# A change to a kernel

A Trainium2 kernel in raw Bass. Each change is traced through the code before it is run; then its result is given, and at the end why.

## The inputs

The reference program's inputs, by name, type and shape:

~~~text
L0_attn_x: float32 [16, 256, 128]
L0_attn_a_log: float32 [128, 16]
L0_attn_b: float32 [128, 16]
L0_attn_c: float32 [128, 16]
L0_attn_dt_w: float32 [128, 128]
L0_attn_dt_b: float32 [128]
L0_attn_conv_w: float32 [128, 1, 3]
L0_attn_conv_b: float32 [128]
L0_ffn_ln_g: float32 [128]
L0_ffn_ln_b: float32 [128]
L0_ffn_Wq: float32 [128, 1024]
L0_ffn_Wk: float32 [128, 1024]
L0_ffn_Wv: float32 [128, 1024]
L0_ffn_q_scale: float32 [16, 1, 64]
L0_ffn_k_scale: float32 [16, 1, 64]
L0_ffn_Wo: float32 [1024, 128]
L0_ffn_gate_w: float32 [128, 8]
L0_ffn_gate_b: float32 [8]
L0_ffn_w1: float32 [8, 128, 512]
L0_ffn_b1: float32 [8, 512]
L0_ffn_w2: float32 [8, 512, 128]
L0_ffn_b2: float32 [8, 128]
~~~

## The kernel

This version passes the check below. Parts that the changes do not touch are left out, as marked.

~~~python
from contextlib import ExitStack
import numpy as np
import concourse.bass as bass
from concourse import mybir
from concourse.alu_op_type import AluOpType as ALU
F32 = mybir.dt.float32
F16 = mybir.dt.float16
BF16 = mybir.dt.bfloat16
ACT = mybir.ActivationFunctionType
AX = mybir.AxisListType
NSEQ, SEQ, D = 16, 256, 128
P = 128
T = SEQ // P
H, DH = 16, 64
NP = H // 2
HD = H * DH
NE, FF = 8, 512
FC = FF // P
DS = 16
NJ = 4 * T
NL = NP
VW = DH + 2
WS = 64.0
LN_EPS, L2_EPS = 1e-5, 1e-12
QK_SCALE = 10.0
DT_MIN, DT_MAX = 0.001, 0.1
MASKED = -1e9
LAST = NSEQ - 1
KG = 14
KN = 8
KO, KOA = 17, 2
KE = 9
KC = 5
KT = T * 16
def build(nc, x, a_log, b, c, dt_w, dt_b, conv_w, conv_b, ln_g, ln_b, Wq, Wk, Wv, q_scale, k_scale,
          Wo, gate_w, gate_b, w1, b1, w2, b2, out):
    ctx = ExitStack()
    with ctx:
        def sb(name, shape, dt=F32):
            return ctx.enter_context(nc.sbuf_tensor(name, shape, dt))
        def sem(name):
            return ctx.enter_context(nc.semaphore(name))
        ident = sb("ident", [P, P])
        identb = sb("identb", [P, P], BF16)
        mask = sb("mask", [P, P])
        maskb = sb("maskb", [P, P], BF16)
        sel = sb("sel", [P, 8, P], BF16)
        wh = sb("wh", [P, 3 * HD], F16)
        wl = sb("wl", [P, 3 * HD], F16)
        w1h = sb("w1h", [P, NE * FF], F16)
        w1l = sb("w1l", [P, NE * FF], F16)
        w2s = sb("w2s", [P, NE * FC, D])
        wos = sb("wos", [P, HD // P, D])
        qsr = sb("qsr", [NP, P])
        ksr = sb("ksr", [NP, P])
        wcr = sb("wcr", [NP, P])
        wcol = sb("wcol", [P, NP])
        dtw = sb("dtw", [P, D])
        dtwT = sb("dtwT", [P, D])
        b1r = sb("b1r", [NE * FC, P])
        b1c = sb("b1c", [P, NE * FC])
        cols = sb("cols", [P, 8])
        lng, lnb, dtb, cb = (cols[:, n:n + 1] for n in range(4))
        half_dtb = sb("half_dtb", [P, 1])
        grow = sb("grow", [P, D])
        brow = sb("brow", [P, D])
        gbrow = sb("gbrow", [P, NE])
        gws = sb("gws", [P, NE])
# ... lines 69 to 98 left out
        nr = sb("nr", [P, NJ * 8])
        QTh = sb("QTh", [P, NP, SEQ], F16)
        QTl = sb("QTl", [P, NP, SEQ], F16)
        KTh = sb("KTh", [P, NP, SEQ], F16)
        KTl = sb("KTl", [P, NP, SEQ], F16)
        Kh = sb("Kh", [P, T, HD], F16)
        Kl = sb("Kl", [P, T, HD], F16)
        Vx = sb("Vx", [P, T, H, VW])
        mxn = sb("mxn", [P, T, 2, P])
        mT = sb("mT", [P, 2, SEQ], BF16)
        P32 = sb("P32", [P, 3, 2, 2 * SEQ])
        rr = sb("rr", [P, 2, 2 * T])
        On = sb("On", [P, 2, T, 2 * DH])
        OT = sb("OT", [P, NP, SEQ])
        ost = sb("ost", [P, T, 6])
# ... lines 114 to 154 left out
        S2 = ctx.enter_context(nc.psum_tensor("S2", [P, 2, 512], F32))
        O2 = ctx.enter_context(nc.psum_tensor("O2", [P, 2, 512], F32))
        O = [O2[:, n, :] for n in range(2)]
        J = [ctx.enter_context(nc.psum_tensor(f"J{n}", [P, 512], F32)) for n in range(2)]
        U2 = ctx.enter_context(nc.psum_tensor("U2", [P, 2, 512], F32))
        U = [U2[:, n, :] for n in range(2)]
# ... lines 161 to 185 left out
        def tiles(ap):
            return ap.rearrange("(t p) d -> p t d", p=P)
        def bodies(prologue, body, tail):
            prologue()
            for i in range(NSEQ):
                body(i, older=i >= 2, old=i >= 1, new=i < LAST, newer=i < LAST - 1)
            tail()
        def from_one(eng, semaphore, value):
            if not isinstance(value, int) or value > 0:
                eng.wait_ge(semaphore, value)
        def chunk(t, kind, half):
            return 4 * half + 2 * t + kind
        def v_bank(s, j):
            return (J if s > 0 else U)[j % 2]
        def max_bank(s, p):
            return O2 if s == 0 and p % 2 == 1 else S2
        def gates_of(s):
            return gate_last if s == LAST else gate
        def sum_of(s):
            return acc_last if s == LAST else acc
        def split_h2(s):
            return (hTh, hTl) if s == LAST else (h2h, h2l)
        def score_bank(p):
            return U2 if p % 2 == 1 else S2
        def z2_bank(s):
            return J[0][:, 0:SEQ] if s == LAST else S2[:, 0, 0:SEQ]
        def logits_bank(s):
            return J[0][:, SEQ:SEQ + T * NE] if s == LAST else S2[:, 1, 0:T * NE]
        def gate_bank(s):
            return J[1] if s == LAST else O[1]
        def y_bank(s):
            return S2[:, 1, 0:SEQ] if s == LAST else O[0][:, 0:SEQ]
        def turned(s, n):
            return n + 1 if s == 0 else NL + (s - 1) * (NP // 2) + n // 2 + 1
        def keys(s, quarter):
            return (s - 1) * (NP // 2) + quarter + 1
        def turn_bank(s, n):
            return J[n % 2] if s == 0 else J[n // 2 % 2]
        def step_bank(s):
            return U[1][:, 0:SEQ] if s == 0 else J[1][:, 0:SEQ]
        TURN_AT = {0: 0, 1: 2, 3: 4, 4: 6}
        MAX_AT = {1 + p: (p,) for p in range(NP)}
# ... lines 228 to 230 left out
            def load_x(s):
                if not isinstance(s, int) or s > 0:
                    sp.wait_ge(g_vec, (s - 1) * KG + 10)
                sp.dma_start(xin[:, :, :], tiles(x[s])).then_inc(x_loaded, 16)
            def load_xres(s):
                if not isinstance(s, int) or s > 0:
                    sp.wait_ge(xb_done, s)
                sp.dma_start(xres[:, :, :], tiles(x[s])).then_inc(xres_loaded, 16)
            def store_out(s):
                sp.wait_ge(e_vec, (s + 1) * KE)
                sp.dma_start(tiles(out[s]), fin[:, :, :]).then_inc(fin_free, 16)
            def turn_keys(s, quarter, low):
                if quarter == 0 and not low:
                    sp.wait_ge(st_ready, s * NP)
                if low:
                    sp.wait_ge(k_lo, keys(s, quarter))
                else:
                    sp.wait_ge(k_hi, (s - 1) * (NP // 2) + quarter + 1)
                src, dst, done = ((Kl, KTl, kt_low) if low else (Kh, KTh, kt_high))
                for p in (2 * quarter, 2 * quarter + 1):
                    for t in range(T):
                        sp.dma_start_transpose(dst[:, p, t * P:(t + 1) * P], src[:, t, p * P:(p + 1) * P]
                                               ).then_inc(done[p], 16)
            def load_w1(half):
                if half == 1:
                    sp.wait_ge(w1_low, W1PARTS)
                e0 = half * NE // 2
                sp.dma_start(W132.rearrange("p (e f) -> p e f", e=NE // 2),
                             w1[e0:e0 + NE // 2].rearrange("e p f -> p e f")).then_inc(d_w1, 16)
# ... lines 260 to 277 left out
            def body(i, older, old, new, newer):
                if not old:
                    load_x(2)
                if not old:
                    load_w1(1)
                if old:
                    load_xres(i)
                if older:
                    store_out(i - 2)
                if new:
                    for quarter in range(NP // 2):
                        turn_keys(i + 1, quarter, False)
                    if newer and i + 3 <= LAST:
                        load_x(i + 3)
                    for quarter in range(NP // 2):
                        turn_keys(i + 1, quarter, True)
            def tail():
                store_out(LAST - 1)
                store_out(LAST)
                sp.wait_ge(fin_free, 16 * (NSEQ + 1))
            bodies(prologue, body, tail)
        @block.tensor
        def _(pe):
            mm, tr = nc.tensor.matmul, nc.tensor.transpose
            def turn(s):
                pe.wait_ge(g_vec, s * KG + 10)
                if not isinstance(s, int) or s > 0:
                    pe.wait_ge(t_lo, turned(s - 1, 6 if s == 1 else 4))
                if s == 1:
                    pe.wait_ge(mt_done, 1)
                for t in range(T):
                    tr(J[0][:, t * P:(t + 1) * P], xn[:, t, :], ident[:, :])
                for t in range(T):
                    last = tr(J[0][:, SEQ + t * P:SEQ + (t + 1) * P], z[:, t, :], ident[:, :])
                last.then_inc(g_tr, 1)
            def split(dst, t, w0, ready):
                hi, lo = hTh[:, t * P:(t + 1) * P], hTl[:, t * P:(t + 1) * P]
                mm(dst, hi, wh[:, w0:w0 + 512], start=True, stop=False)
                mm(dst, lo, wh[:, w0:w0 + 512], start=False, stop=False)
                mm(dst, hi, wl[:, w0:w0 + 512], start=False, stop=True).then_inc(ready, 1)
            def project(s, j):
                if j == 0:
                    pe.wait_ge(g_vec, (s + 1) * KG)
                if j < 2:
                    from_one(pe, mt_done, 2 * s - 1 + j)
                else:
                    pe.wait_ge(qk_raw, s * NJ + j - 1)
                half, rest = divmod(j, 4)
                t, kind = divmod(rest, 2)
                split(J[j % 2][:, :], t, (2 * kind + half) * 512, qk_ready)
            def project_v(s, j):
                if j >= 2:
                    pe.wait_ge(v_done, s * 2 * T + j - 1)
                    if s == 0 and j == 3:
                        pe.wait_ge(tanh_done, 1)
                elif s > 0:
                    pe.wait_ge(qk_raw, (s + 1) * NJ - 1 + j)
                t, w = divmod(j, 2)
                split(v_bank(s, j)[:, :], t, 2 * HD + w * 512, v_ready)
            def turn_qk(s, n):
# ... lines 338 to 348 left out
                for a in range(2):
                    c0 = ((2 * quarter + a) % 4) * P
                    for t in range(T):
                        last = tr(turn_bank(s, n)[:, (a * T + t) * P:(a * T + t + 1) * P],
                                  raw[:, chunk(t, kind, half), c0:c0 + P], ident[:, :])
                last.then_inc(t_ready, 1)
            def scores_for_max(s, p):
                if s == 0:
                    pe.wait_ge(t_hi, 2 * (p // 2) + 2)
                else:
                    pe.wait_ge(t_hi, turned(s, 2 * (p // 2)))
                    pe.wait_ge(kt_high[p], s * KT)
                if p == 0:
                    from_one(pe, ex_done, s * NP)
                    from_one(pe, wo_copied, s)
                elif s == 0:
                    from_one(pe, mx_done, 2 * (p - 1))
                else:
                    pe.wait_ge(mx_done, s * 2 * NP + 2 * p)
                bank = max_bank(s, p)
                for t in range(T):
                    for a in range(2):
                        r = slice(a * DH, (a + 1) * DH)
                        mm(bank[:, a, t * P:(2 * t + 1) * P], QTh[r, p, t * P:(t + 1) * P],
                           KTh[r, p, 0:(t + 1) * P], start=True, stop=False, skip_group_check=True)
                for a in range(2):
                    for c0 in (0, 2 * P):
                        last = mm(bank[:, a, c0:c0 + P], identb[:, :], maskb[:, :], start=False, stop=True,
                                  skip_group_check=True)
                last.then_inc(m_ready, 1)
            def turn_max(s, g):
                pe.wait_ge(mx_done, s * 2 * NP + NP * (g + 1))
                if g == 0:
                    if s == 0:
                        pe.wait_ge(t_lo, NL - 1)
                    elif s < LAST:
                        pe.wait_ge(g_vec, (s + 1) * KG + 12)
                    else:
                        pe.wait_ge(t_lo, turned(s, 4))
                else:
                    pe.wait_ge(tanh_done, s + 1)
                for t in range(T):
                    last = tr(J[g][:, t * P:(t + 1) * P],
                              mxn[:, t, g, :], ident[:, :])
                last.then_inc(mt_ready, 1)
            def scores(s, p):
                if p == 0:
                    pe.wait_ge(t_lo, turned(s, NL - 1))
                    pe.wait_ge(mx_done, (s + 1) * 2 * NP)
                    pe.wait_ge(mt_done, 2 * s + 1)
                elif p == 1:
# ... lines 400 to 409 left out
                if p == NP // 2:
                    pe.wait_ge(mt_done, 2 * s + 2)
                g, hh = divmod(2 * p, 8)
                for kb in range(T):
                    for n in range(4):
                        for a in range(2):
                            r, q = slice(a * DH, (a + 1) * DH), slice(kb * P, SEQ)
                            keys = (sel[r, hh + a, :], KTh[r, p, kb * P:(kb + 1) * P],
                                    KTh[r, p, kb * P:(kb + 1) * P], KTl[r, p, kb * P:(kb + 1) * P])[n]
                            queries = (mT[r, g, q], QTh[r, p, q], QTl[r, p, q], QTh[r, p, q])[n]
                            last = mm(score_bank(p)[:, a, kb * SEQ:kb * P + SEQ], keys, queries,
                                      start=(n == 0), stop=(n == 3), skip_group_check=True)
                last.then_inc(st_ready, 1)
            def weigh(s, p, before):
                pe.wait_ge(sel_done, s * NP + p + 1)
# ... lines 425 to 431 left out
                for t in range(T):
                    for a in range(2):
                        dst = O[p % 2][:, (2 * t + a) * VW:(2 * t + a + 1) * VW]
                        for kb in range(t + 1):
                            c0 = kb * SEQ + (t - kb) * P
                            last = mm(dst, P32[:, p % 3, a, c0:c0 + P], Vx[:, kb, 2 * p + a, :],
                                      start=(kb == 0), stop=(kb == t))
                last.then_inc(pv_done, 1)
            def turn_o(s, p):
                pe.wait_ge(on_done, s * NP + p + 1)
                for t in range(T):
                    last = tr(O[p % 2][:, t * P:(t + 1) * P], On[:, p % 2, t, :], ident[:, :])
                last.then_inc(ot_ready, 1)
            def output(s):
                pe.wait_ge(ot_done, (s + 1) * NP)
                pe.wait_ge(ex_done, (s + 1) * NP)
                for t in range(T):
                    for m in range(HD // P):
                        last = mm(S2[:, 0, t * P:(t + 1) * P], OT[:, m, t * P:(t + 1) * P],
                                  wos[:, m, :], start=(m == 0), stop=(m == HD // P - 1))
                last.then_inc(wo_ready, 1)
            def turn_y(s):
                pe.wait_ge(y_done, (s + 1) * DS)
                if s < LAST:
                    from_one(pe, acc_done, (s * NE - 1) * T)
                for t in range(T):
                    last = tr(y_bank(s)[:, t * P:(t + 1) * P], y[:, s % 2, t * P:(t + 1) * P], ident[:, :])
                last.then_inc(y_tr, 1)
            def turn_z2(s):
                pe.wait_ge(o_vec, s * KO + 7)
                if s < LAST:
                    pe.wait_ge(ex_done, (s + 1) * NP + 3)
                else:
                    pe.wait_ge(mt_done, 2 * s + 1)
                for t in range(T):
                    last = tr(z2_bank(s)[:, t * P:(t + 1) * P], z2[:, t, :], ident[:, :])
                last.then_inc(o_tr, 1)
            def gate_logits(s):
                pe.wait_ge(o_vec, s * KO + 8)
                if s < LAST:
                    pe.wait_ge(ex_done, (s + 1) * NP + 5)
                for t in range(T):
                    last = mm(logits_bank(s)[:, t * NE:(t + 1) * NE], h2T[:, t * P:(t + 1) * P], gws[:, :],
                              start=True, stop=True)
                last.then_inc(o_gate, 1)
            def turn_gate(s, weighed):
                pe.wait_ge(o_vec, s * KO + 15)
                if s < LAST:
                    pe.wait_ge(ot_done, weighed)
                else:
                    pe.wait_ge(mt_done, 2 * s + 2)
                for t in range(T):
                    last = tr(gate_bank(s)[:, t * P:(t + 1) * P], gates_of(s)[:, t, :], ident[:, :])
                last.then_inc(o_gT, 1)
            def gated_b2(s):
                pe.wait_ge(o_vec, s * KO + 16)
                for t in range(T):
                    last = mm(gate_bank(s)[:, SEQ + t * P:SEQ + (t + 1) * P], gateT[0:NE, t * P:(t + 1) * P], b2s[:, :],
                              start=True, stop=True)
                last.then_inc(o_b2, 1)
            def expert_up(s, e):
                hi, lo = split_h2(s)
                for q in (2 * e, 2 * e + 1):
# ... lines 495 to 502 left out
                    for m in range(2):
# ... lines 504 to 507 left out
                        last = mm(dst, w1l[:, f:f + P], hi[:, :], start=False, stop=True)
                    last.then_inc(w1_ready, 1)
            def expert_down(s, e, weighed):
                pe.wait_ge(gelu_done, s * NE * FC + FC * (e + 1))
# ... lines 512 to 519 left out
                for t in range(T):
                    for m in range(FC):
                        last = mm(O[e % 2][:, t * P:(t + 1) * P], hid[:, e % 2, m, t * P:(t + 1) * P],
                                  w2s[:, e * FC + m, :], start=(m == 0), stop=(m == FC - 1))
                last.then_inc(w2_ready, 1)
            def step_sizes(s):
                pe.wait_ge(c_vec, s * KC + 3)
                if s == 0:
                    pe.wait_ge(v_done, 2)
                else:
                    pe.wait_ge(t_lo, turned(s, NL - 1))
                mm(step_bank(s), dtwT[:, :], xf[:, :], start=True, stop=True).then_inc(dt_ready, 1)
            def prologue():
                pe.wait_ge(const_vec, 3)
# ... lines 534 to 563 left out
            def body(i, older, old, new, newer):
                for k in range(NP + 2):
                    if k < NP and k % 2 == 0:
                        scores(i, k)
                        scores(i, k + 1)
                    if old and k == 3:
                        turn_z2(i - 1)
                    if old and k == 5:
                        gate_logits(i - 1)
                    if old and k == 0:
                        turn_y(i - 1)
                    if k == 0:
                        turn_max(i, 1)
                    if new and k < NP:
                        project(i + 1, k)
                    if new and k >= NP:
                        project_v(i + 1, 2 * (k - NP))
                    if 1 <= k <= NP:
                        weigh(i, k - 1, older)
                    if k >= 2:
                        turn_o(i, k - 2)
                    if new and k >= NP:
                        project_v(i + 1, 2 * (k - NP) + 1)
                    if old and k == 9:
                        if not older:
                            pe.wait_ge(w1_low, 2 * W1PARTS)
                        expert_up(i - 1, 0)
                for m in range(NE + 2):
                    if new and m in TURN_AT:
                        turn_qk(i + 1, TURN_AT[m])
                    if m == 0:
                        output(i)
                    if old and m == 1:
                        turn_gate(i - 1, (i + 1) * NP)
                    if new:
                        for p in MAX_AT.get(m, ()):
                            scores_for_max(i + 1, p)
                    if old and 1 <= m < NE:
                        expert_up(i - 1, m)
                    if old and m == 1:
                        gated_b2(i - 1)
                    if not new and m == 4:
                        turn_z2(i)
                    if not new and m == 5:
                        gate_logits(i)
                    if not new and m == 8:
                        turn_gate(i, 0)
                        expert_up(i, 0)
                    if new and m == 8:
                        turn_max(i + 1, 0)
                    if old and 1 <= m <= NE:
                        expert_down(i - 1, m - 1, (i + 1) * NP)
                    if not new and m == 8:
                        gated_b2(i)
                    if newer and m == 6:
                        turn(i + 2)
                    if new and m == 7:
                        step_sizes(i + 1)
            def tail():
                for e in range(1, NE + 1):
                    if e < NE:
                        expert_up(LAST, e)
                    expert_down(LAST, e - 1, 0)
                    if e == 2:
                        turn_y(LAST)
            bodies(prologue, body, tail)
        @block.scalar
        def _(act):
            fn = nc.scalar.activation
            def with_exp_and_ln():
                nc.scalar.preload_act_table_set("natural_log_exp_and_others")
            def with_gelu_and_tanh():
                nc.scalar.preload_act_table_set("gelu_apprx_tanh_and_others")
            def inverse_root(semaphore, at, src, ln, dst, eps):
                fn(ln, src, ACT.Ln, bias=eps).then_inc(semaphore, 1)
                act.wait_ge(semaphore, at + 1)
                fn(dst, ln, ACT.Exp, scale=-0.5).then_inc(semaphore, 1)
            def copy_raw(s, j):
                act.wait_ge(qk_ready, s * NJ + j + 1)
                if s >= 2 and j % 2 == 1:
                    act.wait_ge(k_lo, keys(s - 1, NP // 2 - 1))
                fn(raw[:, j, :], J[j % 2][:, :], ACT.Copy)
                from_one(act, qk_sum, s * NJ + j - 1)
                fn(sq[:, j % 2, :], J[j % 2][:, :], ACT.Square).then_inc(qk_raw, 1)
            def norm_qk(s, half):
                h = slice(half * NJ * 4, (half + 1) * NJ * 4)
                act.wait_ge(qk_sum, s * NJ + (half + 1) * NJ // 2)
                inverse_root(n_act, s * 4 + half * 2, ssq[:, h], nln[:, h], ny[:, h], eps_l2[:, :])
            def copy_v(s, j):
                t, w = divmod(j, 2)
                act.wait_ge(v_ready, s * 2 * T + j + 1)
                if j == 0:
                    from_one(act, pv_done, s * NP)
                fn(Vx[:, t, w * 8:(w + 1) * 8, 0:DH], v_bank(s, j)[:, :].rearrange("p (h d) -> p h d", d=DH),
                   ACT.Copy, scale=1.0 / WS).then_inc(v_done, 1)
            def high(s, n):
# ... lines 660 to 674 left out
                else:
                    act.wait_ge(t_ready, turned(s, n))
                    fn(KTh[:, p:p + 2, :].rearrange("p a q -> p (a q)"), J[n % 2][:, :], ACT.Copy).then_inc(t_hi, 1)
            def copy_max(s, g):
                act.wait_ge(mt_ready, 2 * s + g + 1)
                fn(mT[:, g, :], J[g][:, 0:SEQ], ACT.Copy).then_inc(mt_done, 1)
            def split_w1(half):
                act.wait_ge(d_w1, 16 * (half + 1))
                fn(w1h[:, half * W1COLS:(half + 1) * W1COLS], W132, ACT.Copy, scale=WS).then_inc(w1_high, 1)
            def copy_output(s):
                act.wait_ge(wo_ready, s + 1)
                from_one(act, o_tr, s)
                fn(z2[:, :, :].rearrange("p t d -> p (t d)"), S2[:, 0, 0:SEQ], ACT.Copy).then_inc(wo_copied, 1)
            def gate_exps(s):
                act.wait_ge(o_vec, s * KO + 12)
                for t in range(T):
                    fn(ge[:, t, :], gl[:, t, :], ACT.Exp, bias=gm[:, t:t + 1], accum_out=gs[:, t:t + 1]
                       ).then_inc(o_act, 1)
            def exps(s, p):
                act.wait_ge(st_ready, s * NP + p + 1)
                from_one(act, pv_done, s * NP + p - 2)
                fn(P32[:, p % 3, :, 0:SEQ + P], score_bank(p)[:, :, 0:SEQ + P], ACT.Exp).then_inc(ex_done, 1)
            def copy_ot(s, p):
                act.wait_ge(ot_ready, s * NP + p + 1)
                if p == 0:
                    from_one(act, wo_ready, s)
                fn(OT[:, p, :], O[p % 2][:, 0:SEQ], ACT.Copy).then_inc(ot_done, 1)
            def decay(s, d):
                if d == 0:
                    act.wait_ge(c_vec, s * KC + 5)
                fn(aexp[:, d, :], dt[:, :], ACT.Exp, scale=negA[:, d:d + 1]).then_inc(a_done, 1)
            def step_tanh(s):
                act.wait_ge(dt_ready, s + 1)
                fn(th[:, :], step_bank(s), ACT.Tanh, bias=half_dtb[:, :], scale=0.5
                   ).then_inc(tanh_done, 1)
            def gelus(s, e, parts=(0, 1)):
                for q in (2 * e + part for part in parts):
                    act.wait_ge(w1_ready, s * NE * 2 + q + 1)
                    if q % 2 == 0 and e >= 2:
                        act.wait_ge(w2_ready, s * NE + e - 1)
                    for m in range(2):
                        f = 2 * q + m
                        fn(hid[:, e % 2, f % FC, :], U[q % 2][:, m * SEQ:(m + 1) * SEQ],
                           ACT.Gelu_apprx_tanh, bias=b1c[:, f:f + 1], scale=1.0 / WS).then_inc(gelu_done, 1)
# ... lines 719 to 833 left out
            def tail():
                for e in range(NE):
                    gelus(LAST, e)
            bodies(prologue, body, tail)
        @block.gpsimd
        def _(pool):
            def root_g(s):
                pool.wait_ge(g_vec, s * KG + 6)
                nc.gpsimd.tensor_tensor(gr[:, :, :].rearrange("p a t -> p (a t)"), gve[:, :, :].rearrange(
                    "p a t -> p (a t)"), minus_half[:, :], ALU.pow).then_inc(g_root, 1)
            def root_o(s):
                pool.wait_ge(o_vec, s * KO + 5)
                nc.gpsimd.tensor_tensor(orr[:, :], ove[:, :], minus_half[:, 0:T], ALU.pow).then_inc(o_root, 1)
            def root_e(s):
                pool.wait_ge(e_vec, s * KE + 5)
                nc.gpsimd.tensor_tensor(er[:, :], eve[:, :], minus_half[:, 0:T], ALU.pow).then_inc(e_root, 1)
            def units(s, half, n):
                kind, t = divmod(n, 2)
                pool.wait_ge(n_vec, s * KN + (half + 1) * KN // 2)
                j = chunk(t, kind, half)
                group = raw[:, j, :].rearrange("p (h d) -> p h d", d=DH)
                nc.gpsimd.tensor_tensor(
                    group, group, nr[:, j * 8:(j + 1) * 8].unsqueeze(2).broadcast_to([P, 8, DH]),
                    ALU.mult).then_inc(unit, 1)
            def keys_low(s, quarter):
                p = 2 * quarter
                half, c0 = quarter // 2, quarter % 2 * 2 * P
                pool.wait_ge(k_hi, keys(s, quarter))
                from_one(pool, kt_low[p], (s - 1) * KT)
                from_one(pool, kt_low[p + 1], (s - 1) * KT)
                nc.gpsimd.tensor_tensor(
                    Kl[:, :, p * P:(p + 2) * P], raw[:, 4 * half + 1:4 * half + 4:2, c0:c0 + 2 * P],
                    Kh[:, :, p * P:(p + 2) * P], ALU.subtract).then_inc(k_lo, 1)
            def select(s, p):
                pool.wait_ge(ex_done, s * NP + p + 1)
                diagonal = P32[:, p % 3, :, :].rearrange("p a (n q) -> p (a n) q", q=SEQ)[:, :, 0:P]
                nc.gpsimd.affine_select(out=diagonal, in_=diagonal, compare_op=ALU.is_ge, fill=0.0, base=0,
                                        pattern=[[0, 4], [1, P]], channel_multiplier=-1
                                        ).then_inc(sel_done, 1)
            def x_bias(s):
                pool.wait_ge(xres_loaded, 16 * (s + 1))
                from_one(pool, xy_done, s)
                nc.gpsimd.tensor_tensor(xb[:, :, :], xres[:, :, :],
                                        brow[:, :].unsqueeze(1).broadcast_to([P, T, D]), ALU.add
                                        ).then_inc(xb_done, 1)
            def prologue():
                nc.gpsimd.memset(minus_half[:, :], -0.5).then_inc(n_const, 1)
                nc.gpsimd.memset(ident[:, :], 0.0).then_inc(const_pool, 1)
                nc.gpsimd.memset(mask[:, :], 0.0).then_inc(const_pool, 1)
                nc.gpsimd.memset(sel32, 0.0).then_inc(const_pool, 1)
                pool.wait_ge(const_pool, 2)
# ... lines 885 to 903 left out
            def body(i, older, old, new, newer):
                for k in range(NP + 1):
                    if k < NP:
                        select(i, k)
                    if old and k == 0:
                        root_o(i - 1)
                    if older and k == 0:
                        root_e(i - 2)
                    if newer and k == 4:
                        root_g(i + 2)
                    if new and k in (6, 7):
                        units(i + 1, 0, 2 * k - 12)
                        units(i + 1, 0, 2 * k - 11)
                if new:
                    for n in (2, 3, 0, 1):
                        units(i + 1, 1, n)
                    x_bias(i)
                    for quarter in range(NP // 2):
                        keys_low(i + 1, quarter)
            def tail():
                x_bias(LAST)
                root_o(LAST)
                root_e(LAST - 1)
                root_e(LAST)
            bodies(prologue, body, tail)
        @block.vector
        def _(dve):
            V = nc.vector
            def stats(semaphore, src, st6):
                for t in range(T):
                    V.bn_stats(st6[:, t, :], src(t)).then_inc(semaphore, 1)
            def aggregate(semaphore, done, st6, mv):
                dve.wait_ge(semaphore, done)
                V.memset(pad[:, :], 0.0)
                for t in range(T):
                    V.bn_aggr(mv[:, t, :], st6[:, t, :]).then_inc(semaphore, 1)
            def normalise(semaphore, done, dst, src, mv, r):
                dve.wait_ge(semaphore, done)
                for t in range(T):
                    V.tensor_scalar(dst[:, t, :], src(t), mv[:, t, 0:1], r[:, t:t + 1],
                                    ALU.subtract, ALU.mult).then_inc(semaphore, 1)
            def g_step(s, n):
                at = s * KG
                if n == 0:
                    dve.wait_ge(x_loaded, 16 * (s + 1))
                    stats(g_vec, lambda t: xin[:, t, :], gst)
                elif n == 1:
                    aggregate(g_vec, at + 2, gst, gmv)
                elif n == 2:
                    dve.wait_ge(g_vec, at + 4)
                    V.tensor_scalar(gve[:, 0, :], gmv[:, :, 1], LN_EPS, None, ALU.add).then_inc(g_vec, 1)
                    V.tensor_scalar(gve[:, 1, :], gmv[:, :, 1], 1.0 + LN_EPS, LN_EPS * LN_EPS, ALU.mult, ALU.add
                                    ).then_inc(g_vec, 1)
                elif n == 6:
                    from_one(dve, g_tr, s)
                    dve.wait_ge(g_root, s + 1)
                    normalise(g_vec, at + 6, xn, lambda t: xin[:, t, :], gmv, gr[:, 0, :])
                    normalise(g_vec, at + 6, z, lambda t: xin[:, t, :], gmv, gr[:, 1, :])
                elif n == 7:
                    dve.wait_ge(g_tr, s + 1)
                    from_one(dve, c_vec, (s - 1) * KC + 3)
                    V.tensor_copy(xnT[:, 1:SEQ + 1], J[0][:, 0:SEQ]).then_inc(g_vec, 1)
                    V.tensor_scalar(hT[:, :], J[0][:, SEQ:2 * SEQ], lng, lnb, ALU.mult, ALU.add
                                    ).then_inc(g_vec, 1)
                elif n == 8:
                    dve.wait_ge(g_vec, at + 12)
                    V.tensor_copy(hTh[:, :], hT[:, :]).then_inc(g_vec, 1)
                else:
                    dve.wait_ge(g_vec, at + 13)
                    V.tensor_tensor(hTl[:, :], hT[:, :], hTh[:, :], ALU.subtract).then_inc(g_vec, 1)
            def qk_sums(s, j):
                dve.wait_ge(qk_raw, s * NJ + j + 1)
                V.tensor_reduce(ssq[:, j * 8:(j + 1) * 8], sq[:, j % 2, :].rearrange("p (h d) -> p h d", d=DH),
                                AX.X, ALU.add).then_inc(qk_sum, 1)
            def norm_step(s, half, n):
                at = s * KN + half * KN // 2
                h = slice(half * NJ * 4, (half + 1) * NJ * 4)
                if n == 0:
                    dve.wait_ge(qk_sum, s * NJ + (half + 1) * NJ // 2)
                    V.tensor_scalar(nve[:, h], ssq[:, h], L2_EPS * WS * WS, None, ALU.add).then_inc(n_vec, 1)
                elif n == 1:
                    dve.wait_ge(n_act, s * 4 + half * 2 + 2)
# ... lines 986 to 991 left out
                else:
                    dve.wait_ge(n_vec, at + 3)
                    V.scalar_tensor_tensor(nr[:, h], nw[:, h], 1.5, ny[:, h], ALU.add, ALU.mult
                                           ).then_inc(n_vec, 1)
            def units(s, half, n):
                kind, t = divmod(n, 2)
                dve.wait_ge(n_vec, s * KN + (half + 1) * KN // 2)
                j = chunk(t, kind, half)
                group = raw[:, j, :].rearrange("p (h d) -> p h d", d=DH)
                V.tensor_tensor(group, group, nr[:, j * 8:(j + 1) * 8].unsqueeze(2).broadcast_to([P, 8, DH]),
                                ALU.mult).then_inc(unit, 1)
            def low(s, n):
                quarter, kind = divmod(n, 2)
                p = 2 * quarter
                dve.wait_ge(t_hi, turned(s, n))
                if kind == 0:
                    bank = turn_bank(s, n)
                    V.scalar_tensor_tensor(QTl[:, p, :], bank[:, 0:SEQ], wcol[:, p:p + 1], QTh[:, p, :],
                                           ALU.mult, ALU.subtract)
                    V.scalar_tensor_tensor(QTl[:, p + 1, :], bank[:, SEQ:2 * SEQ], wcol[:, p + 1:p + 2],
                                           QTh[:, p + 1, :], ALU.mult, ALU.subtract).then_inc(t_lo, 1)
                else:
                    V.tensor_tensor(KTl[:, p:p + 2, :].rearrange("p a q -> p (a q)"), J[n % 2][:, :],
                                    KTh[:, p:p + 2, :].rearrange("p a q -> p (a q)"), ALU.subtract
                                    ).then_inc(t_lo, 1)
            def maxima(s, p):
                dve.wait_ge(m_ready, s * NP + p + 1)
                if p == 0:
                    from_one(dve, mt_ready, 2 * s)
                g, hh = divmod(2 * p, 8)
                for t in range(T):
                    V.tensor_reduce(mxn[:, t, g, hh:hh + DH + 2:DH + 1], max_bank(s, p)[:, :, t * P:(2 * t + 1) * P], AX.X, ALU.max,
                                    negate=True).then_inc(mx_done, 1)
            def divide(s, p):
                dve.wait_ge(pv_done, s * NP + p + 1)
                heads = O[p % 2][:, 0:2 * T * VW].rearrange("p (h d) -> p h d", d=VW)
                V.reciprocal(rr[:, p % 2, :].unsqueeze(2), heads[:, :, DH:DH + 1]).then_inc(rr_done, 1)
                dve.wait_ge(rr_done, s * NP + p + 1)
                from_one(dve, ot_ready, s * NP + p - 1)
                V.tensor_tensor(On[:, p % 2, :, :].rearrange("p t (a d) -> p (t a) d", d=DH), heads[:, :, 0:DH],
                                rr[:, p % 2, :].unsqueeze(2).broadcast_to([P, 2 * T, DH]), ALU.mult
                                ).then_inc(on_done, 1)
            def o_step(s, n):
                at = s * KO
                src = lambda t: z2[:, t, :]
                if n == 0:
                    dve.wait_ge(wo_copied, s + 1)
                    stats(o_vec, src, ost)
                elif n == 1:
                    aggregate(o_vec, at + 2, ost, omv)
                elif n == 2:
                    dve.wait_ge(o_vec, at + 4)
                    V.tensor_scalar(ove[:, :], omv[:, :, 1], LN_EPS, None, ALU.add).then_inc(o_vec, 1)
                elif n == 5:
                    dve.wait_ge(o_root, s + 1)
                    normalise(o_vec, at + 5, z2, src, omv, orr)
                elif n == 6:
                    dve.wait_ge(o_tr, s + 1)
                    V.tensor_scalar(h2T[:, :], z2_bank(s), lng, lnb, ALU.mult, ALU.add
                                    ).then_inc(o_vec, 1)
                elif n == 7:
# ... lines 1053 to 1057 left out
                elif n == 9:
                    dve.wait_ge(o_gate, s + 1)
                    V.tensor_tensor(gl[:, :, :], logits_bank(s).rearrange("p (t e) -> p t e", t=T),
                                    gbrow[:, :].unsqueeze(1).broadcast_to([P, T, NE]), ALU.add
                                    ).then_inc(o_vec, 1)
                elif n == 10:
                    dve.wait_ge(o_vec, at + 11)
                    V.tensor_reduce(gm[:, :], gl[:, :, :], AX.X, ALU.max, negate=True).then_inc(o_vec, 1)
                elif n == 12:
                    dve.wait_ge(o_act, (s + 1) * KOA)
# ... lines 1068 to 1080 left out
            def add_expert(s, e):
                dve.wait_ge(w2_ready, s * NE + e + 1)
                for t in range(T):
                    if e > 0:
                        dve.wait_ge(acc_done, s * NE * T + (e - 1) * T + t + 1)
                    elif t == 0:
                        dve.wait_ge(o_vec, (s + 1) * KO)
                    V.scalar_tensor_tensor(sum_of(s)[:, t, :], O[e % 2][:, t * P:(t + 1) * P],
                                           gates_of(s)[:, t, e:e + 1], sum_of(s)[:, t, :], ALU.mult, ALU.add
                                           ).then_inc(acc_done, 1)
            def convolve(s, n):
                if n == 0:
                    V.tensor_scalar(cv[:, 0, :], xnT[:, 1:SEQ + 1], cols[:, 5:6], cb, ALU.mult, ALU.add
                                    ).then_inc(c_vec, 1)
                else:
                    dve.wait_ge(c_vec, s * KC + n)
                    V.scalar_tensor_tensor((cv[:, 1, :], xf[:, :])[n - 1], xnT[:, 2 * n - 2:2 * n - 2 + SEQ],
                                           cols[:, 2 * n + 2:2 * n + 3], cv[:, n - 1, :], ALU.mult, ALU.add
                                           ).then_inc(c_vec, 1)
            def step_inputs(s, n):
                if n == 0:
                    dve.wait_ge(tanh_done, s + 1)
                    half = 0.5 * (DT_MAX - DT_MIN)
                    V.tensor_scalar(dt[:, :], th[:, :], half, half + DT_MIN, ALU.mult, ALU.add
                                    ).then_inc(c_vec, 1)
                else:
                    dve.wait_ge(c_vec, s * KC + 4)
                    V.tensor_tensor(u[:, :], dt[:, :], xf[:, :], ALU.mult).then_inc(c_vec, 1)
            def scan(s, d):
                dve.wait_ge(a_done, s * DS + d + 1)
                if d == 0:
                    dve.wait_ge(c_vec, (s + 1) * KC)
                from_one(dve, y_done, s * DS + d - 1)
                V.tensor_tensor_scan(st[:, d % 2, :], aexp[:, d, :], u[:, :], 0.0, ALU.mult, ALU.add
                                     ).then_inc(scan_done, 1)
            def add_state(s, d):
                dve.wait_ge(scan_done, s * DS + d + 1)
                if d == 0:
                    from_one(dve, y_tr, s - 1)
                    V.tensor_scalar(y[:, s % 2, :], st[:, 0, :], bc[:, 0:1], None, ALU.mult).then_inc(y_done, 1)
                else:
                    dve.wait_ge(y_done, s * DS + d)
                    V.scalar_tensor_tensor(y[:, s % 2, :], st[:, d % 2, :], bc[:, d:d + 1], y[:, s % 2, :],
                                           ALU.mult, ALU.add).then_inc(y_done, 1)
            def e_step(s, n):
                at = s * KE
# ... lines 1127 to 1131 left out
                elif n == 2:
                    dve.wait_ge(e_vec, at + 4)
                    V.tensor_scalar(eve[:, :], emv[:, :, 1], LN_EPS, None, ALU.add).then_inc(e_vec, 1)
                elif n == 5:
                    dve.wait_ge(e_root, s + 1)
# ... lines 1137 to 1142 left out
                else:
                    dve.wait_ge(e_vec, at + 8)
                    dve.wait_ge(fin_free, 16 * (s + 1))
                    dve.wait_ge(xy_done, s + 1)
                    V.tensor_tensor(fin[:, :, :], e2[:, :, :], xy[:, s % 2, :, :], ALU.add).then_inc(e_vec, 1)
            def add_y(s):
                dve.wait_ge(xb_done, s + 1)
                dve.wait_ge(y_tr, s + 1)
                from_one(dve, e_vec, (s - 1) * KE)
                V.tensor_tensor(xy[:, s % 2, :, :].rearrange("p t d -> p (t d)"), y_bank(s),
                                xb[:, :, :].rearrange("p t d -> p (t d)"), ALU.add).then_inc(xy_done, 1)
            def prologue():
                V.memset(pad[:, :], 0.0).then_inc(fin_free, 16)
                V.memset(eps_ln[:, :], LN_EPS)
                V.memset(eps_l2[:, :], L2_EPS * WS * WS)
                V.memset(xnT[:, :], 0.0)
                V.memset(gate[:, :, :].rearrange("p t e -> p (t e)"), 0.0)
                V.memset(gate_last[:, :, :].rearrange("p t e -> p (t e)"), 0.0)
                V.memset(mxn[:, :, :, :].rearrange("p t g c -> p (t g c)"), 0.0)
                V.memset(Vx[:, :, :, :].rearrange("p t h d -> p (t h d)"), 1.0)
                dve.wait_ge(const_pool, 7)
                V.tensor_copy(identb[:, :], ident[:, :]).then_inc(const_vec, 1)
                V.tensor_copy(maskb[:, :], mask[:, :]).then_inc(const_vec, 1)
                V.tensor_copy(sel[:, :, :], sel32).then_inc(const_vec, 1)
                for n in (0, 1, 2, 6):
                    g_step(0, n)
                for n in range(3):
                    if n == 1:
                        dve.wait_ge(d_cols, 16 * 7)
                        for part in range(7, 10):
                            g_step(0, part)
                    dve.wait_ge(w_high, n + 1)
                    V.scalar_tensor_tensor(wl[:, n * HD:(n + 1) * HD], W32[:, n * HD:(n + 1) * HD], WS,
                                           wh[:, n * HD:(n + 1) * HD], ALU.mult, ALU.subtract).then_inc(w_low, 1)
                for n in range(3):
                    convolve(0, n)
                dve.wait_ge(d_small, 16 * 10)
                V.scalar_tensor_tensor(wcr[:, :], qsr[:, :], QK_SCALE, ksr[:, :], ALU.mult, ALU.mult
                                       ).then_inc(setup_vec, 1)
                V.tensor_scalar(half_dtb[:, :], dtb, 0.5, None, ALU.mult)
                V.tensor_tensor(bc[:, :], bs[:, :], cs[:, :], ALU.mult)
                for j in range(NJ):
                    qk_sums(0, j)
                    if j < 3:
                        g_step(1, j)
# ... lines 1188 to 1193 left out
                    if j == 4:
                        dve.wait_ge(setup_act, 3)
                        V.scalar_tensor_tensor(spt[:, 3, :], al[:, :], 0.0, spt[:, 2, :], ALU.max, ALU.add
                                               ).then_inc(setup_vec, 1)
                        for n in range(1, 4):
# ... lines 1199 to 1210 left out
                for n in range(NL):
                    low(0, n)
                    if n % 2 == 1:
                        maxima(0, n - 1)
                        maxima(0, n)
                    if n == 2:
                        g_step(1, 6)
                for n in range(7, 10):
                    g_step(1, n)
                step_inputs(0, 0)
                step_inputs(0, 1)
            def split_w1(half, part, parts):
                dve.wait_ge(w1_high, half + 1)
                n = W1COLS // parts
                c0 = half * W1COLS + part * n
                V.scalar_tensor_tensor(w1l[:, c0:c0 + n], W132[:, part * n:(part + 1) * n], WS,
                                       w1h[:, c0:c0 + n], ALU.mult, ALU.subtract).then_inc(w1_low, 1)
            E_AT = {0: (0, 1, 2), 2: (5, 6), 3: (7,)}
            G_AT = {0: (0, 1), 3: (2,)}
            O_AT = {1: (5,), 3: (6, 7), 4: (8,), 5: (9, 10), 9: (12, 13)}
            O_LAST_AT = {2: (0, 1, 2), 3: (5,), 4: (6, 7, 8), 5: (9, 10), 7: (12, 13), 8: (14,), 9: (15,)}
            SCAN_AT = {1: (0,), 3: (1,), 5: (2,), 6: (3,), 8: (4,), 9: (5,)}
            FIRST_SCAN_AT = {1: (0, 1), 2: (2,), 3: (3,), 4: (4,), 5: (5,), 6: (6,), 7: (7,), 9: (8,)}
            def body(i, older, old, new, newer):
                for k in range(NP + 2):
                    if k >= 2:
                        divide(i, k - 2)
                    if new and k >= 2:
                        qk_sums(i + 1, k - 2)
                    if new and k == 5:
                        norm_step(i + 1, 0, 0)
                    states = (SCAN_AT if old else FIRST_SCAN_AT).get(k, ())
                    if k == 6:
                        for d in states:
                            scan(i, d)
                            add_state(i, d)
                    if new and k == 6:
                        norm_step(i + 1, 0, 1)
                        norm_step(i + 1, 0, 2)
                        norm_step(i + 1, 0, 3)
                    if new and k == 9:
                        norm_step(i + 1, 1, 0)
                    if old and k == 0:
# ... lines 1254 to 1256 left out
                            e_step(i - 2, n)
                    if old:
                        for n in O_AT.get(k, ()):
                            o_step(i - 1, n)
                    if newer:
                        for n in G_AT.get(k, ()):
                            g_step(i + 2, n)
                    if k != 6:
                        for d in states:
                            scan(i, d)
                            add_state(i, d)
                    if not old and 2 <= k < 2 + W1PARTS:
                        split_w1(0, k - 2, W1PARTS)
                    if old and not older and 1 <= k < 1 + W1PARTS:
                        split_w1(1, k - 1, W1PARTS)
                for m in range(NE + 2):
                    if old and m == 2:
                        o_step(i - 1, 15)
                    if old and m >= 2:
                        add_expert(i - 1, m - 2)
                    if old and m == 0:
                        for d in (6, 7):
                            scan(i, d)
                            add_state(i, d)
                    if new and m == 0:
                        low(i + 1, 0)
                        for n in range(1, 4):
                            norm_step(i + 1, 1, n)
                    if old and 2 <= m <= NE:
                        scan(i, m + 7)
                        add_state(i, m + 7)
                    if not old and 1 <= m <= 7:
                        scan(i, m + 8)
                        add_state(i, m + 8)
                    if old and m == 1:
                        o_step(i - 1, 14)
                    if new and m > 0 and m in TURN_AT:
                        low(i + 1, TURN_AT[m])
                    if new:
                        for p in MAX_AT.get(m, ()):
                            maxima(i + 1, p)
                    if old and m == 1:
                        scan(i, m + 7)
# ... lines 1300 to 1322 left out
            def tail():
                E_TAIL = {0: (0, 1, 2), 1: (5, 6), 2: (7,)}
                for e in range(NE):
                    for n in E_TAIL.get(e, ()):
                        e_step(LAST - 1, n)
                    add_expert(LAST, e)
                    if e == 2:
                        add_y(LAST)
                for n in (0, 1, 2, 5, 6, 7):
                    e_step(LAST, n)
            bodies(prologue, body, tail)
_INS = ['x', 'a_log', 'b', 'c', 'dt_w', 'dt_b', 'conv_w', 'conv_b']
_FFN = ['ln_g', 'ln_b', 'Wq', 'Wk', 'Wv', 'q_scale', 'k_scale', 'Wo', 'gate_w', 'gate_b', 'w1', 'b1', 'w2', 'b2']
def kernel(**inputs):
    import concourse.bacc as bacc
    from concourse.bass_utils import run_bass_kernel_spmd
    nc = bacc.Bacc("TRN2", target_bir_lowering=False, num_devices=1)
    arrays, args = {}, []
    for name in [f"L0_attn_{n}" for n in _INS] + [f"L0_ffn_{n}" for n in _FFN]:
        a = np.ascontiguousarray(inputs[name])
        arrays[f"in_{name}"] = a
        args.append(nc.dram_tensor(f"in_{name}", a.shape, mybir.dt.from_np(a.dtype), kind="ExternalInput").ap())
    shape = inputs["L0_attn_x"].shape
    args.append(nc.dram_tensor("out_dram", shape, F32, kind="ExternalOutput").ap())
# ... lines 1347 to 1350 left out
~~~

## The check

Each version is built for the chip and then run in the instruction-level simulator with its race detector on. The run must end, and the outputs must be finite and agree with the reference within bounds. A version can fail by a data race, a semaphore race, a deadlock, NaN or inf, wrong values, a read of memory that it has not written, or a refusal by the build. The simulator fills memory that was never written with NaN and refuses most reads of bytes that still belong to an earlier tile. The race detector takes semaphore waits and drains, with what follows from them, as order. Queue order serves between TensorE's matmuls and transposes, except in the row-tile case below; on another engine it does not order a compute instruction's write after an earlier compute instruction's read, whatever the distance. It also counts as data races, when nothing orders them, two engines on one PSUM bank and 32-partition quadrant, reads included; two matmuls from different row tiles of one tiling mode into one bank and quadrant; and two Pool instructions in which different Q7 cores both read or both write the same 16 partitions, the cores being counted from each operand's start partition. A wait on an engine's compute instruction covers its earlier compute instructions. Most reads of SBUF or PSUM bytes last written under another tensor's name are refused, padding included.

## Change 1, to the kernel above

~~~diff
--- before.py
+++ after.py
@@ -44,6 +44,8 @@
         identb = sb("identb", [P, P], BF16)
         mask = sb("mask", [P, P])
         maskb = sb("maskb", [P, P], BF16)
+        maskw = sb("maskw", [P, T * P])
+        masked = [sb(f"masked{t}", [P, 2, (t + 1) * P]) for t in range(T)]
         sel = sb("sel", [P, 8, P], BF16)
         wh = sb("wh", [P, 3 * HD], F16)
         wl = sb("wl", [P, 3 * HD], F16)
@@ -369,12 +371,13 @@
                 for t in range(T):
                     for a in range(2):
                         r = slice(a * DH, (a + 1) * DH)
-                        mm(bank[:, a, t * P:(2 * t + 1) * P], QTh[r, p, t * P:(t + 1) * P],
-                           KTh[r, p, 0:(t + 1) * P], start=True, stop=False, skip_group_check=True)
-                for a in range(2):
-                    for c0 in (0, 2 * P):
-                        last = mm(bank[:, a, c0:c0 + P], identb[:, :], maskb[:, :], start=False, stop=True,
-                                  skip_group_check=True)
+                        last = mm(bank[:, a, t * P:(2 * t + 1) * P], QTh[r, p, t * P:(t + 1) * P],
+                           KTh[r, p, 0:(t + 1) * P], start=True, stop=s > 0, skip_group_check=True)
+                if s == 0:
+                    for a in range(2):
+                        for c0 in (0, 2 * P):
+                            last = mm(bank[:, a, c0:c0 + P], identb[:, :], maskb[:, :], start=False, stop=True,
+                                      skip_group_check=True)
                 last.then_inc(m_ready, 1)
             def turn_max(s, g):
                 pe.wait_ge(mx_done, s * 2 * NP + NP * (g + 1))
@@ -1020,6 +1023,17 @@
                     from_one(dve, mt_ready, 2 * s)
                 g, hh = divmod(2 * p, 8)
                 for t in range(T):
+                    if s > 0:
+                        if t == 0:
+                            dve.wait_ge(mx_done, s * 2 * NP + 2 * p)
+                        for a in range(2):
+                            c = hh + a * (DH + 1)
+                            last = V.tensor_tensor_reduce(
+                                masked[t][:, a, :], max_bank(s, p)[:, a, t * P:(2 * t + 1) * P],
+                                maskw[:, (1 - t) * P:T * P], -1.0, 3e38, ALU.add, ALU.min,
+                                accum_out=mxn[:, t, g, c:c + 1])
+                        last.then_inc(mx_done, 1)
+                        continue
                     V.tensor_reduce(mxn[:, t, g, hh:hh + DH + 2:DH + 1], max_bank(s, p)[:, :, t * P:(2 * t + 1) * P], AX.X, ALU.max,
                                     negate=True).then_inc(mx_done, 1)
             def divide(s, p):
@@ -1163,6 +1177,8 @@
                 dve.wait_ge(const_pool, 7)
                 V.tensor_copy(identb[:, :], ident[:, :]).then_inc(const_vec, 1)
                 V.tensor_copy(maskb[:, :], mask[:, :]).then_inc(const_vec, 1)
+                V.memset(maskw[:, 0:P], 0.0)
+                V.tensor_copy(maskw[:, P:T * P], mask[:, :])
                 V.tensor_copy(sel[:, :, :], sel32).then_inc(const_vec, 1)
                 for n in (0, 1, 2, 6):
                     g_step(0, n)
@@ -1229,7 +1245,7 @@
             G_AT = {0: (0, 1), 3: (2,)}
             O_AT = {1: (5,), 3: (6, 7), 4: (8,), 5: (9, 10), 9: (12, 13)}
             O_LAST_AT = {2: (0, 1, 2), 3: (5,), 4: (6, 7, 8), 5: (9, 10), 7: (12, 13), 8: (14,), 9: (15,)}
-            SCAN_AT = {1: (0,), 3: (1,), 5: (2,), 6: (3,), 8: (4,), 9: (5,)}
+            SCAN_AT = {1: (0,), 3: (1,), 4: (2,), 5: (3,), 6: (4,), 8: (5,), 9: (6,)}
             FIRST_SCAN_AT = {1: (0, 1), 2: (2,), 3: (3,), 4: (4,), 5: (5,), 6: (6,), 7: (7,), 9: (8,)}
             def body(i, older, old, new, newer):
                 for k in range(NP + 2):
@@ -1275,7 +1291,7 @@
                     if old and m >= 2:
                         add_expert(i - 1, m - 2)
                     if old and m == 0:
-                        for d in (6, 7):
+                        for d in (7,):
                             scan(i, d)
                             add_state(i, d)
                     if new and m == 0:
~~~

### Trace

1. The diff, hunk by hunk.
- Hunk 1: new SBUF tensors `maskw` [128, 256] fp32, `masked0` [128, 2, 128] and `masked1` [128, 2, 256] fp32.
- Hunk 2, `scores_for_max`: the score matmuls get `stop=s > 0`. The mask matmuls into `S2`/`O2` run only for s == 0. `m_ready` moves to the last score matmul for s > 0.
- Hunk 3, `maxima`, s > 0: a wait on `mx_done`, then two `tensor_tensor_reduce` per t. They read `S2` and `maskw`, write `masked[t]`, and accumulate into `mxn` columns hh and hh+65. One `mx_done` increment per t.
- Hunk 4, vector prologue: a memset and a copy fill `maskw`.
- Hunks 5 and 6: `SCAN_AT` covers states 0..6 with new k values; m == 0 runs state 7 only.

2. Space. Growth per partition is 1024 + 1024 + 2048 = 4096 bytes. Lines 69 to 98 and 114 to 154 hold allocations and are left out, so the total cannot be formed. The printed tensors alone are large (`wh`+`wl` 12 KiB, `w1h`+`w1l` 16 KiB, `w2s` 16 KiB, Q/K splits 24 KiB, `P32` 12 KiB), so a refusal for space stays possible but unproved.

3. TensorE side for s > 0. For t = 0 the output is columns 0:128 and for t = 1 columns 128:384, each in bank a of `S2`. Each matmul now has `start=True, stop=True`. Operand rows are 0:64 for a = 0 and 64:128 for a = 1. These are two row tiles, writing banks 0 and 1 respectively, so no bank is shared between row tiles within the group. The t = 1 start clears the bank's written-bits; the Trainium skill's "PSUM — Partial Sum Buffer" says this clears bits and leaves data, so columns 0:128 survive. `m_ready` now rides on the t = 1, a = 1 matmul. Does it cover the a = 0 matmuls? The Trainium skill's "TensorE: Matmul & The Clock Gate" states that matmuls start and end in program order, and the check lets a wait cover earlier instructions of the engine. One increment per p remains: s = 1, p = 0 gives 9, and `maxima` waits for `s * NP + p + 1` = 9.

4. Removed block. The mask matmuls carried no waits of their own, but they were full-array writes between row-tiled groups. Can a row-tiled write by another tile now meet the same bank unordered? The next `scores_for_max(s, p+1)` waits `mx_done >= s * 2 * NP + 2 * p` at its own p, which follows `m_ready`. `scores(s, 0)` waits `mx_done >= (s + 1) * 2 * NP`. Both close through VectorE. `turn_z2` and `gate_logits` write `S2` after `ex_done` waits, in the following k loop. `output(i)` precedes `scores_for_max(i+1, 0)`, which waits on `wo_copied`. Every neighbour on `S2` is semaphore-ordered.

5. Did the old mask reach both diagonals? In the old code, columns 0:128 had their bits cleared by the t = 1 start. The mask matmul with `start=False` at c0 = 0 therefore overwrote the t = 0 scores with the mask, whose maximum is 0. At c0 = 256 it accumulated. The t = 0 shift was thus 0, a shift that cancels in the softmax quotient. The new code gives a true maximum for t = 0, so the value changes but the quotient does not.

6. Mask alignment. For t = 0, `maskw[:, 128:256]` is the mask, 128 wide, against columns 0:128. For t = 1, `maskw[:, 0:256]` is zeros then mask, against columns 128:384, that is keys 0:128 unmasked and keys 128:256 diagonal. The outputs `masked[t][:, a, :]` are 128 and 256 wide. Shapes agree. Only one tensor input lies in PSUM, and all operands start at partition 0.

7. Arithmetic. The arguments read as op0 = add, scale −1.0, reduce = min with seed 3e38. Then min of −(score+mask) equals −max(score+mask), the same as `ALU.max, negate=True`. Masked entries become +1e9, finite and never the minimum. 3e38 lies below the fp32 maximum. The Trainium skill does not say how `tensor_tensor_reduce` orders its arguments or which op pairs it allows; this is a risk for the build and is not settled by printed lines. A shift of wrong sign would overflow only near exp(88); scores are bounded by unit norms times `QK_SCALE` and the scales.

8. `mxn` columns. The old slice `hh:hh + DH + 2:DH + 1` selects hh and hh+65. The new `c = hh + a * (DH + 1)` gives the same: p = 0 gives 0 and 65; p = 3 gives 6 and 71; p = 7 gives g = 1, 6 and 71. The write after TensorE's read in `turn_max` is closed by `from_one(dve, mt_ready, 2 * s)` at p = 0, kept ahead of the loop, and it covers both g of s−1.

9. `mx_done` counts. Still two per p. The new wait is `s * 2 * NP + 2 * p`: s = 1, p = 0 needs 16, the total after sequence 0; p = 4 needs 24; s = 15, p = 7 needs 254. Each value comes from VectorE's own earlier increments, so it is met, and one engine increments in order. The wait orders the rewrite of `masked0` and `masked1` after the previous p's writes, since that p's last increment covers all four instructions. Within one p the four outputs and four accumulator columns are disjoint. Is the increment on `last` enough for the a = 0 accumulator? A wait covers earlier instructions, so `turn_max` sees both columns.

10. `maskw` readiness. It is written under its own name in full: 0:128 by memset, 128:256 by copy from `mask`, after `dve.wait_ge(const_pool, 7)`. Neither write increments anything. Is the first read, `maxima(1, 0)`, ordered after them? The later VectorE instructions increment `mx_done`, and the wait for 16 covers all earlier VectorE work including these two writes. TensorE's `const_vec >= 3` still comes from the `sel` copy.

11. Scan schedule. For old bodies the order is 0 (k=1), 1 (3), 2 (4), 3 (5), 4 (6), 5 (8), 6 (9), 7 (m=0), 8 (m=1), 9..15 (m=2..8): sixteen states in ascending order, so `scan_done` and `y_done` counts hold. Each scan waits `a_done >= s * DS + d + 1`. Can the earlier waits deadlock? State 2 moves from k=5 to 4, state 3 from 6 to 5, state 4 from 8 to 6, state 6 from m=0 to k=9. Where ScalarE issues `decay` lies in lines 719 to 833, left out. `decay` waits only at d == 0, on `c_vec`, and `aexp[:, d, :]` has one slot per state. No printed line forms a cycle. If ScalarE placed `decay(i, 4)` after work that needs `norm_step(i + 1, 0, 1)` or `divide` at k = 7, one would form; this cannot be tested here.

12. Weighing. No printed line yields a race, an unwritten read or a wrong shape. The open risks, in the order they would be met: a build refusal over 4 KiB more SBUF or over the new instruction's form, then a deadlock from the earlier scans against the unseen ScalarE order, then a wrong shift. None is shown. The riskiest new access is the repeated write of `masked[t]` and first read of `maskw`, closed by `dve.wait_ge(mx_done, s * 2 * NP + 2 * p)`. The version is expected to pass.

Verdict before the run: it passes the check (chance of passing: 66 in 100).

### Result

The version passed the check.

## Why change 1 passed

A near version failed with a data race:

~~~text
RaceCondition: Single-core race (core 0)
WRITE(masked) without proper synchronization with prior op WRITE(masked) which is DVE instruction #175, but this WRITE is only synchronized with DVE instructions through #171.
Prior Instruction I-15275 : DVE TENSOR_TENSOR_REDUCE_ADD_MIN wait:S[mt_ready]>=2 out=[dt.float32@masked_set:[[256, 128], [1, 128]], dt.float32@mxn_set:[[512, 128], [1, 1]]] in=[dt.float32@S2_set:[[1024, 128], [1, 128]], dt.float32@maskw_set+128:[[256, 128], [1, 128]], 300000000000000000000000000000000000000, -1] isa_opcode=174 verify=True op_name=TENSOR_TENSOR_REDUCE_ADD_MIN rd1_en=True subdim=0 shape=CustomDveShape.TTSS imm2=0.0 row=1 perf_max=0 stateful=False 
[cut]
~~~

From that version to this one:

~~~diff
--- before.py
+++ after.py
@@ -46,5 +46,5 @@
         maskb = sb("maskb", [P, P], BF16)
         maskw = sb("maskw", [P, T * P])
-        masked = sb("masked", [P, T * P])
+        masked = [sb(f"masked{t}", [P, 2, (t + 1) * P]) for t in range(T)]
         sel = sb("sel", [P, 8, P], BF16)
         wh = sb("wh", [P, 3 * HD], F16)
@@ -1025,8 +1025,10 @@
                 for t in range(T):
                     if s > 0:
+                        if t == 0:
+                            dve.wait_ge(mx_done, s * 2 * NP + 2 * p)
                         for a in range(2):
                             c = hh + a * (DH + 1)
                             last = V.tensor_tensor_reduce(
-                                masked[:, 0:(t + 1) * P], max_bank(s, p)[:, a, t * P:(2 * t + 1) * P],
+                                masked[t][:, a, :], max_bank(s, p)[:, a, t * P:(2 * t + 1) * P],
                                 maskw[:, (1 - t) * P:T * P], -1.0, 3e38, ALU.add, ALU.min,
                                 accum_out=mxn[:, t, g, c:c + 1])
~~~

The riskiest place is `masked`, the output that `tensor_tensor_reduce` writes beside `accum_out`. The deciding rule comes from the message and the check: a VectorE write over an earlier VectorE write needs a wait or an explicit drain, and queue order is not enough.

The near version had one `masked` of [P, T * P], and all four instructions of a p wrote `masked[:, 0:(t + 1) * P]` with no wait. I-15275 carries `wait:S[mt_ready]>=2`, 128 columns and `maskw_set+128`, so it is s = 1, p = 0, t = 0, a = 0. The racing write is likely a = 1 of the same t; the message is cut.

The disjoint outputs keep this version right; the added wait repeats an order across p that the wait on `m_ready` already carries, since TensorE waits for the same `mx_done` counts before it. `masked[t][:, a, :]` gives each (t, a) its own bytes. `dve.wait_ge(mx_done, s * 2 * NP + 2 * p)` orders reuse across p: it asks for 16 at s = 1, p = 0 and 254 at s = 15, p = 7, all earlier increments, and by the check's rule it covers earlier VectorE instructions, the two `maskw` writes included. Either change alone: not run.

The Trainium skill's "VectorE: DVE Perf Modes" measures stale same-engine reads after writes, not write after write. No printed line reads `masked`, so the near fault is likely harmless on a chip (not run).

The trace in hindsight. Step 9 decided it: four disjoint outputs within one p; its `mx_done` values across p (16, 24, 254) recount. Step 10 closed `maskw` by the same wait.

The pass settles, for the build, the 4096 bytes of space (step 2) and the instruction's form (step 7; the near version's message prints `ADD_MIN`, 3e38, -1; a moderate shift of either sign cancels in the quotient, so the pass alone does not prove the sign), and, for the simulator, the scan deadlock (step 11).

Steps 2 and 11 rested on left-out lines and said so. Steps 5 and 7 assumed the contents of `mask`, whose fill after the memset is left out; step 7 guessed the argument order. Step 11's list of moves omits state 5, from k = 9 to 8.

To carry over. When a VectorE reduction in raw Bass gains a full-size scratch output beside `accum_out`, check that consecutive instructions write disjoint bytes of it, and that each reuse sits behind a wait that covers the previous write or behind an explicit drain.
